# A change to a kernel

A Trainium2 kernel in raw Bass. Each change is traced through the code before it is run; then its result is given, and at the end why.

## The inputs

From the reference program:

~~~python
kernel_name = 'mk_gnn_preln_d2_gnn_r8_89a80f'
~~~

The reference program's inputs, by name, type and shape:

~~~text
x: float32 [6250, 64]
src: int32 [206250]
dst: int32 [206250]
edge_attr_64: float32 [206250, 64]
edge_weight: float32 [206250]
L0_gnn_W1: float32 [128, 64]
L0_gnn_b1: float32 [64]
L0_gnn_W2: float32 [64, 64]
L0_gnn_b2: float32 [64]
L0_gnn_U1: float32 [128, 64]
L0_gnn_c1: float32 [64]
L0_gnn_U2: float32 [64, 64]
L0_gnn_c2: float32 [64]
~~~

## The kernel

This version passes the check below. Parts that the changes do not touch are left out, as marked.

~~~python
from contextlib import ExitStack
import concourse.bass as bass
from concourse import mybir
ALU = mybir.AluOpType
ACT = mybir.ActivationFunctionType
F32 = mybir.dt.float32
I32 = mybir.dt.int32
BF16 = mybir.dt.bfloat16
F16 = mybir.dt.float16
AX_X = mybir.AxisListType.X
ds = bass.ds
P = 128
D = 64
T = 8
GE = P * T
W = 40
RING = 3
TWO = 2
NP = 125
BLK = 5
CN = NP * BLK
BC = BLK * D
# ... lines 23 to 25 left out
ROUND = 12582912.0
# ... lines 27 to 32 left out
def steps(eng, count, unroll, body):
    assert count % unroll == 0
    for slot in range(unroll):
        body(slot, slot)
    with eng.Fori(1, count // unroll) as turn:
        for slot in range(unroll):
            body(turn * unroll + slot, slot)
def piped(eng, count, unroll, stages, between=None, alone=None):
    assert count % unroll == 0
    longest = max(lag for lag, _ in stages)
    alone = alone or -(-max(longest, 1) // unroll) * unroll
    def step(c, s):
        for lag, body in stages:
            if not isinstance(c, int) or 0 <= c - lag < count:
                body(c - lag, (s - lag) % unroll)
    for c in range(alone):
        step(c, c % unroll)
    if between:
        between()
    with eng.Fori(alone // unroll, count // unroll) as turn:
        for s in range(unroll):
# ... lines 54 to 59 stand in the diff
    assert alone % unroll == 0 and alone >= longest
    def step(c, s):
        for lag, body in stages:
            if not isinstance(c, int) or 0 <= c - lag < count:
                body(c - lag, (s - lag) % unroll)
    for c in range(alone):
        step(c, c % unroll)
    with eng.Fori(alone // unroll, whole) as turn:
        for s in range(unroll):
            step(turn * unroll + s, s)
    for c in range(whole * unroll, count + longest):
        step(c, c % unroll)
def wait_step(eng, sem, g, each=1):
    if not isinstance(g, int) or g >= 0:
        eng.wait_ge(sem, (g + 1) * each)
def wait_count(eng, sem, n):
    if n > 0:
        eng.wait_ge(sem, n)
def build(nc, x, src, dst, edge_attr, edge_weight, w1, b1, w2, b2, u1, c1, u2, c2, out):
    N = x.shape[0]
    E = src.shape[0]
    NB = N // NP
    CHUNKS = NB // BLK
    FULL = E // GE
    GROUPS = FULL + 1
    OVERLAP = FULL * GE - (E - GE)
    HALF = (GROUPS // 2 + 1, GROUPS // 2 - 1)
# ... lines 87 to 91 left out
    KEYS = NB * WT
    PARAMETERS = 9
    WINDOWS = -(-N // W)
    assert GROUPS % 2 == 0 and HALF[0] % 2 == 0 and max(HALF) <= P and KEYS <= 512
    assert N == NB * NP and NB == CHUNKS * BLK and CHUNKS % 2 == 0 and FULL % RING == 0
    per_group = N * GE / E
    SUMMED = [min(GROUPS, -int(-(CN * (c + 1) + SLACK) // per_group) + 1) for c in range(CHUNKS)]
# ... lines 99 to 111 left out
    adjacency = [nc.dram_tensor(f"adjacency{h}", (HALF[h], P, ROW), F32, kind="Internal").ap() for h in range(2)]
    partial = nc.dram_tensor("partial", (BATCHES, P, COLS), F32, kind="Internal").ap()
    with ExitStack() as ctx:
# ... lines 115 to 118 left out
        def sem(name):
            return ctx.enter_context(nc.semaphore(name))
        x_all = sb("x_all", [NP, NB * D])
# ... lines 122 to 129 left out
        sq = sb("sq", [NP, 2, BC])
        nodes = sb("nodes", [P, 2 * N + W])
        hT = nodes[0:D + 1, 0:N]
        acc1 = nodes[0:D + 1, N:]
        acc2 = nodes[0:D, 0:N + W]
        t_stage = sb("t_stage", [D + 1, 2, CN])
        stage = sb("stage", [P, STAGE * ROW])
        tiles = stage[:, :].rearrange("p (s h c) -> p s h c", s=STAGE, h=NB)
        early = stage[:, 0:10 * GE].rearrange("g (k h e) -> g k h e", k=5, h=2)
        wgt_g = early[:, 0]
        dst_i = early[:, 1].bitcast(I32)
        rel_g = early[:, 1]
        src_i = early[:, 2].bitcast(I32)
        hi_g = early[:, 2]
        src_f = early[:, 3]
# ... lines 145 to 152 left out
        base = sb("base", [P, 2])
# ... lines 154 to 170 left out
        lo_g = rings[:, 0:2 * GE].rearrange("g (h e) -> g h e", h=2)
# ... lines 172 to 182 left out
        def quad(at, n):
            return bld_bf[:, 2 * at:2 * at + 4 * n].rearrange("p (e t) -> p e t", t=4)
        hot_eq = [quad(s * QW, P) for s in range(2)]
        hot_w = [[quad(2 * QW + s * (PARTS * QW + KW) + k * QW, P) for k in range(PARTS)] for s in range(2)]
        hot_key = [bld_bf[:, 2 * at:2 * at + 4 * KEYS].rearrange("p (t c) -> p t c", t=4)
                   for at in (2 * QW + PARTS * QW, 2 * QW + 2 * PARTS * QW + KW)]
# ... lines 189 to 201 left out
        w1a = sb("w1a", [D + 1, D])
# ... lines 203 to 211 left out
        ea_bank = pair[0][:, 0, :]
        q_bank = pair[0][:, 1, :]
        sum_bank = pair[1][:, 0, :]
        mid_bank = pair[1][:, 1, :]
        build_bank = [pair[2][:, 0, :], pair[2][:, 1, :], pair[3][:, 0, :]]
        u_bank = [pair[3][:, 1, 0:COLS], pair[3][:, 0, 0:COLS]]
        turn_bank = pair[2][:, 0, 0:D]
        add_bank = pair[2][0:D, 1, 0:2 * W]
        def wide(slot):
            return pair[slot][0:D, :, :].rearrange("f b n -> f (b n)")[:, 0:BLK * P].rearrange(
# ... lines 222 to 229 stand in the diff
        wgt_loaded = sem("wgt_loaded")
        par_loaded = sem("par_loaded")
        consts_set = sem("consts_set")
        iotas_set = sem("iotas_set")
        twice_made = sem("twice_made")
        pool_step = sem("pool_step")
        pe_held = sem("pe_held")
        ones_set = sem("ones_set")
        src_made = sem("src_made")
        hi_made = sem("hi_made")
        lo_made = sem("lo_made")
# ... lines 241 to 279 left out
        t1_made = sem("t1_made")
# ... lines 281 to 327 left out
        def blocks(dram, c):
            return dram[ds(c * CN, CN), :].rearrange("(b p) f -> p b f", p=NP)
        def chunked(t, c):
            return t[:, ds(c * BC, BC)]
        def by_block(ap):
            return ap.rearrange("p (b f) -> p b f", f=D)
# ... lines 334 to 337 left out
        def edge_row(place):
            return E - GE if isinstance(place, int) and place == 0 else (place - 1) * GE
        def first_of(h):
            return h * HALF[0]
        def gathered_wait(eng, g, slot, before):
            turns = -(-(before - slot) // RING) if before else 0
            if isinstance(g, int):
                eng.wait_ge(gathered[slot], (g // RING + 1 + turns) * 16 * T)
            else:
                eng.wait_ge(gathered[slot], ((g - slot) // RING + 1 + turns) * 16 * T)
        def kept_group(g):
# ... lines 349 to 371 stand in the diff
                sp.dma_start(ea_ring[:, slot, :].rearrange("p (t f) -> p t f", f=D),
                             rows_of).then_inc(ea_loaded[slot], 16)
# ... lines 374 to 380 stand in the diff
                skip = ready_for(g // 2) * BLK * GC
                sp.wait_ge(tile_kept, (g + 1) * T)
                dram, at = kept_group(g)
                sp.dma_start(dram[at, :, skip:ROW], stage[:, g % STAGE * ROW + skip:(g % STAGE + 1) * ROW]
                             ).then_inc(adj_stored[g % STAGE], 16)
            def store_partial(b):
                n = direct_upto(b)
                sp.wait_ge(direct_kept, n)
                sp.dma_start(partial[b, :, :], s_stage[:, n % 2, :]).then_inc(s_stored[n % 2], 16)
            def load_partial(b):
                n = direct_upto(b) - 1
                if n >= SLOTS:
                    sp.wait_ge(piece_used, FIRST_PIECE[b - SLOTS + 1])
                sp.dma_start(s_back[:, n % SLOTS, :], partial[b, :, :]).then_inc(s_loaded[n % SLOTS], 16)
            def load_piece(b, n, low, high):
                slot = n % PIECES
                if n >= PIECES:
                    sp.wait_ge(piece_used, n - PIECES + 1)
                width = (high - low) * BLK * GC
                dram, at = kept_group(2 * b)
                sp.dma_start(piece[:, slot, 0:2 * width].rearrange("p (g w) -> p g w", g=2),
                             dram[at:at + 2, :, low * BLK * GC:high * BLK * GC].rearrange("g p w -> p g w")).then_inc(piece_loaded[slot], 16)
            def store_out(c, slot):
                wait_step(sp, out_staged, c)
                sp.dma_start(blocks(out, c), by_block(chunked(x_all, c))).then_inc(out_stored[slot], 16)
# ... lines 406 to 417 left out
            def fast_end():
                sp.wait_ge(direct_kept, direct_upto(BATCHES - 1))
                for s in range(STAGE):
                    sp.wait_ge(adj_stored[s], 16 * len(range(s, GROUPS, STAGE)))
                for s in range(2):
                    n = direct_upto(BATCHES - 1)
                    sp.wait_ge(s_stored[s], 16 * sum(i % 2 == s for i in range(1, n + 1)))
# ... lines 425 to 435 left out
            def store_t2(c, slot):
                wait_step(sp, h2_staged, c)
                sp.dma_start(blocks(table2, c), by_block(chunked(row_all, c))).then_inc(t2_stored[slot], 16)
            sp.wait_ge(fast_made, 2)
            fast = sp.value_load(fast_i[0:1, 0:1], min_val=0, max_val=1)
            with sp.If(fast > 0):
                fast_groups()
                fast_end()
            with sp.Else():
                steps(sp, GROUPS, TWO, load_ea)
                steps(sp, CHUNKS, 2, store_t2)
                for s in range(2):
                    sp.wait_ge(t2_stored[s], 16 * CHUNKS // 2)
                steps(sp, CHUNKS, 2, store_out)
            for s in range(2):
                sp.wait_ge(t1_stored[s], 16 * CHUNKS // 2)
                sp.wait_ge(out_stored[s], 16 * CHUNKS // 2)
        @block.gpsimd
        def _(pool):
            pool.memset(eps[:, :], 1e-5).then_inc(consts_set, 1)
            pool.memset(ones[:, :], 1.0).then_inc(consts_set, 1)
# ... lines 457 to 459 left out
            pool.affine_select(out=ident[:, :], in_=ident[:, :], compare_op=ALU.not_equal, fill=1.0, base=0,
                               pattern=[[-1, P]], channel_multiplier=1).then_inc(consts_set, 1)
            pool.iota(iota[:, :], [[1, 2 * W]], base=0, channel_multiplier=0,
                      allow_small_or_imprecise_dtypes=True).then_inc(consts_set, 1)
            pool.memset(bad[:, :], 0.0).then_inc(consts_set, 1)
            pool.memset(t_stage[:, :, :], 1.0).then_inc(consts_set, 1)
            pool.dma_start(w1a[0:D, :], w1[0:D, :]).then_inc(w1_loaded, 16)
            pool.dma_start(w1a[D:D + 1, :], b1.rearrange("(o f) -> o f", o=1)).then_inc(w1_loaded, 16)
            for to, of in ((w1b2[0:D, 0:D], w1[D:2 * D, :]),
                           (w1b2[D:P, D:P], w1[D:2 * D, :]), (w2b[0:D, :], w2),
                           (w2b[D:D + 1, :], b2.rearrange("(o f) -> o f", o=1)),
                           (u1a[0:D, :], u1[0:D, :]), (u1b[:, :], u1[D:2 * D, :]), (u2_s[0:D, :], u2),
                           (u1a[D:D + 1, :], c1.rearrange("(o f) -> o f", o=1)),
                           (u2_s[D:D + 1, :], c2.rearrange("(o f) -> o f", o=1))):
                pool.dma_start(to, of).then_inc(par_loaded, 16)
            for t in (t_base, t_max, t_min):
                pool.memset(t[:, :, :], 0.0).then_inc(consts_set, 1)
            pool.memset(base[:, :], 0.0).then_inc(consts_set, 1)
            pool.iota(least[:, :], [[HALF[0], 2]], base=-1, channel_multiplier=1,
                      allow_small_or_imprecise_dtypes=True).then_inc(consts_set, 1)
# ... lines 480 to 516 stand in the diff
                        out=rows[:, slot, t, :], out_offset=None, in_=table,
                        in_offset=bass.IndirectOffsetOnAxis(ap=idx[:, g, t:t + 1], axis=0),
                    ).then_inc(gathered[slot], 16)
            def gather1(g):
                if g >= RING:
                    pool.wait_ge(pre_made, g - RING + 1)
                gather(table1, g, g % RING)
            def gather2(g):
                if g >= RING:
                    pool.wait_ge(group_done, GROUPS + g - RING + 1)
# ... lines 527 to 533 stand in the diff
            for g in range(GROUPS):
                gather1(g)
            pool.wait_ge(pre_made, GROUPS)
            pool.wait_ge(fast_made, 2)
            fast = pool.value_load(fast_i[0:1, 0:1], min_val=0, max_val=1)
            with pool.If(fast > 0):
                pool.nop()
            with pool.Else():
                for s in range(2):
                    pool.wait_ge(t2_stored[s], 16 * CHUNKS // 2)
                for g in range(GROUPS):
                    gather2(g)
        @block.scalar
        def _(act):
            def square(n):
                def body(c, slot):
                    wait_step(act, ln_cent, c + (n - 1) * CHUNKS)
                    act.activation(sq[:, slot, :], chunked(cent, c), ACT.Square).then_inc(ln_sq, 1)
                return body
            def root(n):
                def body(c, slot):
                    wait_step(act, ln_var, c + (n - 1) * CHUNKS)
# ... lines 556 to 567 stand in the diff
                wait_step(act, t1_made, c)
                act.copy(chunked(row_all, c), tall(slot)).then_inc(t1_staged, 1)
            def keep(j, to):
                h, q = j // 2 % 2, j % 2
                g0, n = first_of(h), HALF[h]
                act.wait_ge(table_turned, j + 1)
                act.copy(to[:, g0:g0 + n, 4 * q:4 * q + 4].rearrange("p g t -> p t g"),
                         pair[3][:, j % 2, :].rearrange("p (t g) -> p t g", g=P)[:, :, 0:n]).then_inc(kept_act, 1)
# ... lines 576 to 582 stand in the diff
                keep(j, wgt)
            act.wait_ge(base_turned, 2)
            for h in range(2):
                last = act.copy(base_row[:, first_of(h):first_of(h) + HALF[h]],
                                pair[3][0:1, 1, h * P:h * P + HALF[h]])
            last.then_inc(base_made, 1)
            for h in range(2):
                b0, n = first_of(h) // 2, HALF[h] // 2
                act.wait_ge(cols_turned, h + 1)
                turned = pair[2][:, h, 0:HALF[h]].rearrange("c (b o) -> c b o", o=2)
                for o in range(2):
                    last = act.copy(node_off[o * D:(o + 1) * D, b0:b0 + n], turned[o * D:(o + 1) * D, :, o])
            last.then_inc(cols_kept, 1)
            def keep_eaT(g, slot, bank):
                wait_step(act, ea_turned, g)
                wait_step(act, q_made, g - TWO)
                act.copy(eaT[:, slot, :, :].rearrange("p a e -> p (a e)"), bank).then_inc(eaT_kept, 1)
# ... lines 600 to 603 left out
            def keep_tile(g, t):
# ... lines 605 to 609 left out
                act.copy(tiles[:, g % STAGE, :, t * WT:(t + 1) * WT],
                         build_bank[i % 3][:, 0:KEYS].rearrange("p (h w) -> p h w", w=WT)).then_inc(tile_kept, 1)
            def keep_partial(b):
# ... lines 613 to 616 left out
                act.copy(s_stage[:, n % 2, :], u_bank[0]).then_inc(direct_kept, 1)
            def relu_g(c, half):
                cols = (0, SPLIT * NP) if half == 0 else (SPLIT * NP, CN)
                act.wait_ge(g_made, 2 * c + half + 1)
                wait_count(act, up_made, c)
                act.activation(t_stage[0:D, 0, cols[0]:cols[1]], mid_bank[0:D, 0:cols[1] - cols[0]],
                               ACT.Relu).then_inc(g_staged, 1)
            def clear_sums(c):
                last = N + W if c == CHUNKS - 1 else (c + 1) * CN
                act.wait_ge(g_made, 2 * c + 2)
                act.activation(acc2[:, c * CN:last], ones[0:D, 0:1].to_broadcast([D, last - c * CN]), ACT.Copy,
                               scale=0.0).then_inc(acc2_cleared, 1)
            def fast_groups():
# ... lines 630 to 632 left out
                for s in range(GROUPS + 6):
# ... lines 634 to 645 left out
                    for c in range(CHUNKS):
# ... lines 647 to 652 left out
                        if s == SUMMED[c] + 3:
                            square(2)(c, 0)
                        if s == SUMMED[c] + 4:
                            root(2)(c, 0)
            def keep_u(b):
# ... lines 658 to 661 left out
                act.copy(u_side[:, b % 2, :].rearrange("p (g c) -> p g c", g=2)[:, :, 0:GC],
                         u_bank[b % 2].rearrange("p (g c) -> p g c", g=2)).then_inc(u_kept, 1)
            def keep_turned(b):
                act.wait_ge(u_turned, b + 1)
                wait_count(act, f_made, b - 1)
                act.copy(u_turn[:, b % 2, :], turn_bank).then_inc(u_turn_kept, 1)
# ... lines 668 to 673 left out
            def stage_g(c, slot):
                wait_step(act, g_made, c)
                wait_step(act, up_made, c - 2)
                act.activation(t_stage[0:D, slot, :].rearrange("f (b n) -> f b n", n=NP),
                               wide(slot)[:, :, 0:NP], ACT.Relu).then_inc(g_staged, 1)
            def stage_a(c, slot):
                wait_step(act, a_turned, c - 2)
                act.copy(t_stage[0:D, slot, :], acc2[:, ds(c * CN, CN)]).then_inc(a_staged, 1)
# ... lines 682 to 688 left out
            with act.Else():
# ... lines 690 to 692 left out
                piped(act, CHUNKS, 2, ((0, stage_g), (2, root(2)), (1, square(2))))
# ... lines 694 to 697 left out
                steps(act, CHUNKS, 2, stage_a)
        @block.tensor
        def _(pe):
            def hold():
                pe.sem_inc(pe_held, 1)
            pe.wait_ge(consts_set, 6)
            def turn_half(j):
                h, q = j // 2 % 2, j % 2
                n = HALF[h]
                of = (src_f, lo_g, wgt_g, key_g, rel_g)[j // 4]
                for t in range(4 * q, 4 * q + 4):
                    last = pe.transpose(pair[3][:, j % 2, (t % 4) * P:(t % 4) * P + n],
                                        of[0:n, h, t * P:(t + 1) * P], ident[0:n, 0:n])
                last.then_inc(table_turned, 1)
            def turn_sources():
                for j in range(4):
                    pe.wait_ge(src_made, j // 2 + 1)
                    if j >= 2:
                        pe.wait_ge(kept_act, j - 1)
                    turn_half(j)
            def turn_h(c, slot):
                wait_step(pe, h_staged, c)
                wait_step(pe, hT_staged, c - 2)
                hold()
                for b in range(BLK):
                    last = pe.transpose(wide(slot)[:, b, 0:NP], h_stage[:, slot, b * D:(b + 1) * D],
                                        ident[0:NP, 0:NP])
                last.then_inc(h_turned, 1)
# ... lines 726 to 744 stand in the diff
            pe.transpose(pair[3][0:D, 0, 0:D + 1], w2b[:, :], ident[0:D + 1, 0:D + 1]).then_inc(w2_turned, 1)
            pe.wait_ge(w2_kept, 1)
            pe.matmul(pair[3][0:D + 1, 1, 0:D], w2bT[:, :], u1b[:, :], start=True, stop=True).then_inc(w2u_made, 1)
            pe.wait_ge(w2u_kept, 1)
            pe.wait_ge(bad_made, 3)
            pe.matmul(pair[3][:, 0, 0:2 * T + 2], ones[:, :], bad[:, :], start=True, stop=True).then_inc(bad_summed, 1)
            pe.wait_ge(cols_made, 1)
            pe.wait_ge(t1_staged, CHUNKS)
            for h in range(2):
                n = HALF[h]
                pe.transpose(pair[2][:, h, 0:n], t_cols[0:n, h, :], ident[0:n, 0:n]).then_inc(cols_turned, 1)
            pe.wait_ge(base_set, 1)
            for h in range(2):
                pe.transpose(pair[3][0:1, 1, h * P:h * P + HALF[h]], base[0:HALF[h], h:h + 1],
                             ident[0:HALF[h], 0:HALF[h]]).then_inc(base_turned, 1)
# ... lines 760 to 770 left out
            pe.wait_ge(ones_set, 1)
            pe.wait_ge(consts_set, 15)
            pe.wait_ge(fast_made, 2)
            fast = pe.value_load(fast_i[0:1, 0:1], min_val=0, max_val=1)
            def turn_ea(g, slot, bank):
                pe.wait_ge(ea_loaded[slot], g // TWO * 16 + 16) if isinstance(g, int) else \
                    pe.wait_ge(ea_loaded[slot], (g - slot) // TWO * 16 + 16)
                for a in range(T // 2):
                    last = pe.transpose(bank[:, a * P:(a + 1) * P],
                                        ea_ring[:, slot, a * P:(a + 1) * P], ident[:, :])
                last.then_inc(ea_turned, 1)
            def make_q(g, slot, bank):
                wait_step(pe, eaT_kept, g)
                for a in range(T // 2):
                    last = pe.matmul(bank[:, a * P:(a + 1) * P], eaT[:, slot, a, :], w1b2[:, :],
                                     start=True, stop=True)
                last.then_inc(q_made, 1)
            def segment(out, lhs, slot, hot_slot, m):
                for t in range(T):
                    last = pe.matmul(out[0:m, 0:W], lhs[:, slot, t, 0:m], hot[:, hot_slot, t, :],
                                     start=(t == 0), stop=(t == T - 1))
                return last
# ... lines 793 to 797 left out
            def build_tile(g, t):
# ... lines 799 to 803 left out
                for k in range(PARTS):
                    last = pe.matmul(build_bank[i % 3][:, 0:KEYS], hot_w[q % 2][k][:, :, u], hot_key[q % 2][:, u, :],
                                     start=(k == 0), stop=(k == PARTS - 1))
                last.then_inc(tile_built, 1)
            def direct(b, half):
                many = ready_for(b) * BLK
                low, high = (0, many // 2) if half == 0 else (many // 2, many)
# ... lines 811 to 815 left out
                for h in range(low, high):
                    last = pe.matmul(half_of(u_bank[0], h), h2[:, h * D:(h + 1) * D], tiles[0:NP, slot:slot + 2, h, :],
                                     start=(h < 2), stop=(h >= many - 2))
                if half == 1:
                    last.then_inc(direct_done, 1)
            def make_g(c, half):
                cols = (0, SPLIT * NP) if half == 0 else (SPLIT * NP, CN)
# ... lines 823 to 827 left out
                for w, of in ((u1a, hT), (w2u, acc1)):
                    last = pe.matmul(mid_bank[0:D, 0:cols[1] - cols[0]], w[:, :],
                                     of[:, c * CN + cols[0]:c * CN + cols[1]], start=(w is u1a), stop=(w is w2u))
                last.then_inc(g_made, 1)
            def make_up(c):
                pe.wait_ge(g_staged, 2 * c + 2)
                for b in range(BLK):
                    last = pe.matmul(mid_bank[0:NP, b * D:(b + 1) * D], t_stage[:, 0, b * NP:(b + 1) * NP],
                                     u2_s[:, :], start=True, stop=True)
                last.then_inc(up_made, 1)
# ... lines 838 to 867 left out
            def multiply(b):
# ... lines 869 to 875 left out
                for i, (low, high) in enumerate(pieces(b)):
# ... lines 877 to 883 left out
                    for h in range(low * BLK, high * BLK):
                        last = pe.matmul(half_of(bank, h), h2[:, h * D:(h + 1) * D], held[:, :, h - low * BLK, :],
                                         start=(not begun and h < 2), stop=(h >= NB - 2))
                    last.then_inc(piece_used, 1)
# ... lines 888 to 897 left out
            def turn_sums(c):
                pe.wait_ge(acc2_added, 2 * (LAST_BATCH[c] + 1))
                wait_count(pe, out_staged, c)
                for b in range(BLK):
                    n0 = c * CN + b * NP
                    last = pe.transpose(mid_bank[0:NP, b * D:(b + 1) * D], acc2[:, n0:n0 + NP], ident[0:D, 0:D])
                last.then_inc(a_turned, 1)
# ... lines 905 to 936 left out
            def slow_g(c, slot):
                wait_step(pe, g_staged, c - 2)
                for b0, nb in ((0, 4), (4, 1)):
                    for w, of in ((u1a, hT), (w2u, acc1)):
                        last = pe.matmul(wide(slot)[:, b0:b0 + nb, 0:NP], w[:, :],
                                         of[:, ds(c * CN + b0 * NP, nb * NP)].rearrange("f (b n) -> f b n", n=NP),
                                         start=(w is u1a), stop=(w is w2u))
                last.then_inc(g_made, 1)
            def slow_up(c, slot):
                wait_step(pe, g_staged, c)
                wait_step(pe, x1_made, c - 2)
                for b in range(BLK):
                    last = pe.matmul(tall(slot)[:, b * D:(b + 1) * D], t_stage[:, slot, b * NP:(b + 1) * NP],
                                     u2_s[:, :], start=True, stop=True)
                last.then_inc(up_made, 1)
            def slow_out(c, slot):
# ... lines 953 to 955 left out
                for b in range(BLK):
                    last = pe.transpose(tall(slot)[:, b * D:(b + 1) * D], t_stage[0:D, slot, b * NP:(b + 1) * NP],
                                        ident[0:D, 0:D])
                last.then_inc(a_turned, 1)
# ... lines 960 to 962 left out
            with pe.Else():
                in_turns(pe, GROUPS, TWO, ((3, slow1), (0, slow_turn), (1, slow_q)), ALONE)
                pe.wait_ge(turn_made, 1)
                piped(pe, CHUNKS, 2, ((0, slow_g), (1, slow_up)))
                steps(pe, FULL, RING, slow2)
                slow2(FULL, 0)
                steps(pe, CHUNKS, 2, slow_out)
        @block.vector
        def _(dve):
            def centre(n):
                def body(c, slot):
                    k = c + (n - 1) * CHUNKS
                    dve.tensor_reduce(of_chunk(row_sum, c), by_block(chunked(x_all, c)), AX_X,
                                      ALU.add).then_inc(ln_sum, 1)
                    wait_step(dve, ln_sum, k)
                    dve.tensor_scalar(of_chunk(mean, c), of_chunk(row_sum, c), 1.0 / D, None,
                                      ALU.mult).then_inc(ln_mean, 1)
                    wait_step(dve, ln_mean, k)
                    dve.tensor_tensor(by_block(chunked(cent, c)), by_block(chunked(x_all, c)),
                                      spread(of_chunk(mean, c), D), ALU.subtract).then_inc(ln_cent, 1)
                return body
            def variance(n):
                def body(c, slot):
                    wait_step(dve, ln_sq, c + (n - 1) * CHUNKS)
                    dve.tensor_reduce(of_chunk(var, c), by_block(sq[:, slot, :]), AX_X, ALU.add).then_inc(ln_var, 1)
                return body
            def normalise(n, c, to, staged):
                k = c + (n - 1) * CHUNKS
                wait_step(dve, ln_std, k)
                dve.reciprocal(of_chunk(rstd, c), of_chunk(std, c)).then_inc(ln_rstd, 1)
                wait_step(dve, ln_rstd, k)
                dve.scalar_tensor_tensor(out=by_block(to), in0=by_block(chunked(cent, c)), scalar=0.0,
                                         in1=spread(of_chunk(rstd, c), D), op0=ALU.max,
                                         op1=ALU.mult).then_inc(staged, 1)
# ... lines 997 to 1009 stand in the diff
                dve.tensor_copy(base[0:n, h:h + 1], dst_i[0:n, h, 0:1]).then_inc(base_begun, 1)
            for h in range(2):
                n = HALF[h]
                dve.wait_ge(t_base_made, h + 1)
                dve.tensor_tensor(tiled(key_g[0:n, h, :]), tiled(dst_i[0:n, h, :]), spread(t_base[0:n, h, :], P),
                                  ALU.subtract).then_inc(t_rel_made, 1)
            for h in range(2):
                n = HALF[h]
                dve.wait_ge(t_rel_made, h + 1)
# ... lines 1019 to 1021 left out
            for h in range(2):
                dve.tensor_scalar(t_off[:, h, :], t_base[:, h, :], base[:, h:h + 1], None,
                                  ALU.subtract).then_inc(t_off_made, 1)
            dve.tensor_scalar(least[:, :], least[:, :], per_group, SLACK - 1.0, ALU.mult,
                              ALU.subtract).then_inc(least_made, 1)
# ... lines 1027 to 1029 left out
            dve.tensor_tensor(t_end[:, :, :], t_off[:, :, :], t_max[:, :, :], ALU.add).then_inc(t_off_made, 1)
            dve.wait_ge(t_bad_made, 1)
            dve.scalar_tensor_tensor(out=t_bad[:, :, :], in0=t_max[:, :, :], scalar=WT - 0.5, in1=t_bad[:, :, :],
                                     op0=ALU.is_gt, op1=ALU.add).then_inc(t_bad_made, 1)
            for h in range(2):
                for o in range(2):
                    dve.tensor_tensor(t_cols[:, h, o * D:o * D + GC].rearrange("g (t w) -> g t w", w=WT),
                                      spread(t_off[:, h, :], WT),
                                      col_off[:, o, :].rearrange("g (t w) -> g t w", w=WT),
                                      ALU.add)
            dve.nop().then_inc(cols_made, 1)
            dve.wait_ge(t_bad_made, 2)
            dve.scalar_tensor_tensor(out=t_bad[:, :, :], in0=t_off[:, :, :], scalar=0.0, in1=t_bad[:, :, :],
                                     op0=ALU.is_lt, op1=ALU.add).then_inc(t_bad_made, 1)
            dve.wait_ge(least_made, 1)
            for h in range(2):
                n = HALF[h]
                dve.tensor_tensor(bad[0:n, 2 * T + h:2 * T + h + 1], base[0:n, h:h + 1], least[0:n, h:h + 1],
                                  ALU.is_lt).then_inc(bad_made, 1)
            dve.wait_ge(t_bad_made, 3)
            dve.wait_ge(t_off_made, 3)
# ... lines 1051 to 1056 stand in the diff
                dve.scalar_tensor_tensor(out=key_g[0:n, h, :], in0=hi_g[0:n, h, :], scalar=float(WT),
                                         in1=key_g[0:n, h, :], op0=ALU.mult, op1=ALU.add
                                         ).then_inc(key_masked if h else key_made, 1)
                if h == 0:
                    dve.wait_ge(key_made, 1)
                    dve.memset(key_g[0:1, 0, 0:OVERLAP], FAR).then_inc(key_masked, 1)
            dve.wait_ge(w2_turned, 1)
            dve.tensor_copy(w2bT[:, :], pair[3][0:D, 0, 0:D + 1]).then_inc(w2_kept, 1)
            dve.wait_ge(w2u_made, 1)
            dve.tensor_copy(w2u[:, :], pair[3][0:D + 1, 1, 0:D]).then_inc(w2u_kept, 1)
            dve.wait_ge(bad_summed, 1)
            dve.tensor_reduce(bad_all[:, :], pair[3][:, 0, 0:2 * T + 2], AX_X, ALU.add).then_inc(bad_counted, 1)
            dve.wait_ge(bad_counted, 1)
            dve.tensor_scalar(fast_f[:, :], bad_all[:, :], 0.5, None, ALU.is_lt).then_inc(fast_made, 1)
            dve.wait_ge(fast_made, 1)
            dve.tensor_copy(fast_i[:, :], fast_f[:, :]).then_inc(fast_made, 1)
            dve.tensor_scalar(base[:, :], base[:, :], fast_f[:, :], None, ALU.mult).then_inc(base_set, 1)
            dve.tensor_tensor(twice[:, :], ident[:, 0:D], ident[:, D:P], ALU.add).then_inc(twice_made, 1)
            dve.wait_ge(base_set, 1)
            for h in range(2):
                n = HALF[h]
                dve.tensor_scalar(rel_g[0:n, h, :], dst_i[0:n, h, :], base[0:n, h:h + 1], None,
                                  ALU.subtract).then_inc(rel_masked if h else rel_made, 1)
# ... lines 1080 to 1082 left out
            def keep(j, to):
                h, q = j // 2 % 2, j % 2
                g0, n = first_of(h), HALF[h]
                dve.wait_ge(table_turned, j + 1)
                dve.tensor_copy(to[:, g0:g0 + n, 4 * q:4 * q + 4].rearrange("p g t -> p t g"),
# ... lines 1088 to 1095 left out
            dve.tensor_tensor(w_left, wgt, part[0][:, :, :], ALU.subtract).then_inc(w_split, 1)
# ... lines 1097 to 1099 left out
            dve.tensor_tensor(w_left, w_left, part[1][:, :, :], ALU.subtract).then_inc(w_split, 1)
# ... lines 1101 to 1106 left out
            dve.wait_ge(consts_set, 15)
# ... lines 1108 to 1113 left out
            def at_group(table, g):
                return table[:, g, :] if isinstance(g, int) else table[:, ds(g, 1), :].rearrange("p o t -> p (o t)")
            def add_product(g, place, bank):
# ... lines 1117 to 1120 left out
                dve.tensor_tensor(pre[:, slot, :, :], rows[:, place % RING, :, :],
                                  bank.rearrange("p (t f) -> p t f", f=D), ALU.add).then_inc(pre_made, 1)
# ... lines 1123 to 1126 left out
            def add_sums(g):
# ... lines 1128 to 1131 left out
                dve.tensor_tensor(to, to, sum_bank[0:D + 1, 0:W], ALU.add).then_inc(acc_added, 1)
            def make_quad(q):
# ... lines 1134 to 1140 left out
                for k in range(PARTS):
                    last = dve.tensor_tensor(hot_w[q % 2][k], hot_eq[q % 2], over(part[k][:, g, t:t + 4], P), ALU.mult)
                last.then_inc(quad_made, 1)
            def add_up(c, up):
                wait_step(dve, up_made, c)
                dve.tensor_tensor(chunked(x_all, c), chunked(x_all, c), up, ALU.add).then_inc(x1_made, 1)
                wait_step(dve, x1_made, c)
            def stage_h2(c, slot):
                normalise(2, c, chunked(row_all, c), h2_staged)
            def fast_groups():
                make_quad(0)
                make_quad(1)
                for s in range(GROUPS + 6):
# ... lines 1154 to 1161 left out
                    for c in range(CHUNKS):
                        if s == SUMMED[c] + 3:
                            add_up(c, mid_bank[0:NP, 0:BC])
                            centre(2)(c, 0)
                        if s == SUMMED[c] + 4:
                            variance(2)(c, 0)
                        if s == SUMMED[c] + 5:
                            stage_h2(c, 0)
            def put(b):
                for o in range(2):
# ... lines 1172 to 1176 left out
                    dve.tensor_tensor(to, to, add_bank[:, o * W:(o + 1) * W], ALU.add).then_inc(acc2_added, 1)
            def fast_end():
# ... lines 1179 to 1181 left out
                for i in range(BATCHES + 4):
# ... lines 1183 to 1188 left out
                    for c in range(CHUNKS):
                        if i == LAST_BATCH[c] + 3:
                            dve.wait_ge(a_turned, c + 1)
                            dve.tensor_tensor(chunked(x_all, c), chunked(x_all, c), mid_bank[0:NP, 0:BC],
                                              ALU.add).then_inc(out_staged, 1)
            def windows(acc, m, g, done, weigh):
                n0 = (g + done) * WINDOWS
                dve.tensor_copy(key_now[:, :], at_group(rel, g)).then_inc(key_moved, 1)
                moved0 = (g + done) * (WINDOWS + 1)
                with dve.Fori(0, WINDOWS) as k:
# ... lines 1199 to 1201 left out
                    dve.wait_ge(whot_made, n0 + k + 1)
                    if weigh:
                        dve.tensor_tensor(hot[:, 0, :, :], hot[:, 0, :, :], over_window(at_group(wgt, g)),
                                          ALU.mult).then_inc(whot_weighed, 1)
                    dve.tensor_scalar(key_now[:, :], key_now[:, :], -float(W), None,
                                      ALU.add).then_inc(key_moved, 1)
                    dve.wait_ge(wseg_made, n0 + k + 1)
                    to = acc[:, ds(k * W, W)]
                    dve.tensor_tensor(to, to, pair[3][0:m, 0, 0:W], ALU.add).then_inc(wacc_added, 1)
                    dve.wait_ge(wacc_added, n0 + k + 1)
# ... lines 1212 to 1218 left out
            def slow_up(c, slot):
                add_up(c, tall(slot))
            def slow_out(c, slot):
                wait_step(dve, a_turned, c)
                dve.tensor_tensor(chunked(x_all, c), chunked(x_all, c), tall(slot),
                                  ALU.add).then_inc(out_staged, 1)
# ... lines 1225 to 1227 left out
            with dve.Else():
                in_turns(dve, GROUPS, TWO * RING, ((3, slow1),), ALONE)
                dve.nop().then_inc(turn_made, 1)
                piped(dve, CHUNKS, 2, ((2, variance(2)), (1, slow_up), (1, centre(2)), (2, stage_h2)), alone=4)
                dve.wait_ge(acc2_cleared, 1)
                steps(dve, FULL, RING, slow2)
                slow2(FULL, 0)
                dve.nop().then_inc(turn_made, 1)
                steps(dve, CHUNKS, 2, slow_out)
_INS = ['x', 'src', 'dst', 'edge_attr_64', 'edge_weight', 'L0_gnn_W1', 'L0_gnn_b1', 'L0_gnn_W2', 'L0_gnn_b2',
# ... lines 1238 to 1254 left out
~~~

## The check

Each version is built for the chip and then run in the instruction-level simulator with its race detector on. The run must end, and the outputs must be finite and agree with the reference within bounds. A version can fail by a data race, a semaphore race, a deadlock, NaN or inf, wrong values, a read of memory that it has not written, or a refusal by the build. The simulator fills memory that was never written with NaN and refuses most reads of bytes that still belong to an earlier tile.

## Change 1, to the kernel above

~~~diff
--- before.py
+++ after.py
@@ -54,6 +54,13 @@
             step(turn * unroll + s, s)
     for c in range(count, count + longest):
         step(c, c % unroll)
+def unrolled(count, stages, at, between):
+    for c in range(count + max(lag for lag, _ in stages)):
+        if c == at:
+            between()
+        for lag, body in stages:
+            if 0 <= c - lag < count:
+                body(c - lag, (c - lag) % 2)
 def in_turns(eng, count, unroll, stages, alone):
     longest = max(lag for lag, _ in stages)
     whole = count // unroll
@@ -222,8 +229,7 @@
                 "f (b n) -> f b n", n=P)
         def tall(slot):
             return pair[2][0:NP, slot, 0:BC]
-        x_begun = sem("x_begun")
-        x_loaded = sem("x_loaded")
+        x_loaded = [sem(f"x_loaded{c}") for c in range(CHUNKS)]
         w1_loaded = sem("w1_loaded")
         src_loaded = sem("src_loaded")
         dst_loaded = sem("dst_loaded")
@@ -349,23 +355,22 @@
             return (adjacency[0], g) if g < HALF[0] else (adjacency[1], g - HALF[0])
         def half_of(bank, i):
             return bank[i % 2 * D:(i % 2 + 1) * D, :]
+        def load_x(eng, c):
+            eng.dma_start(by_block(chunked(x_all, c)), blocks(x, c)).then_inc(x_loaded[c], 16)
+        def load_groups(eng, tile, dram, loaded):
+            split = (HALF[0] - 1) * GE
+            for h, g0, n, start in ((0, 1, HALF[0] - 1, 0), (1, 0, HALF[1], split)):
+                many = n // 16 * 16
+                of = dram[start:start + n * GE].rearrange("(g e) -> g e", e=GE)
+                eng.dma_start(tile[g0:g0 + many, h, :], of[0:many, :]).then_inc(loaded, 16)
+                eng.dma_start(tile[g0 + many:g0 + n, h, :], of[many:n, :]).then_inc(loaded, 16)
+            eng.dma_start(tile[0:1, 0, :], dram[E - GE:E].rearrange("(o e) -> o e", o=1)).then_inc(loaded, 16)
         block = ctx.enter_context(nc.Block())
         @block.sync
         def _(sp):
             for c in range(0, CHUNKS, 2):
-                sp.dma_start(by_block(x_all[:, c * BC:(c + 2) * BC]),
-                             x[c * CN:(c + 2) * CN, :].rearrange("(b p) f -> p b f", p=NP)
-                             ).then_inc(x_loaded if c else x_begun, 16)
-            def load_groups(tile, dram, loaded):
-                sp.dma_start(tile[0:1, 0, :], dram[E - GE:E].rearrange("(o e) -> o e", o=1)).then_inc(loaded, 16)
-                split = (HALF[0] - 1) * GE
-                sp.dma_start(tile[1:HALF[0], 0, :],
-                             dram[0:split].rearrange("(g e) -> g e", e=GE)).then_inc(loaded, 16)
-                sp.dma_start(tile[0:HALF[1], 1, :],
-                             dram[split:FULL * GE].rearrange("(g e) -> g e", e=GE)).then_inc(loaded, 16)
-            load_groups(src_i, src, src_loaded)
-            load_groups(dst_i, dst, dst_loaded)
-            load_groups(wgt_g, edge_weight, wgt_loaded)
+                load_x(sp, c)
+            load_groups(sp, dst_i, dst, dst_loaded)
             def load_ea(g, slot):
                 wait_step(sp, ea_turned, g - TWO)
                 rows_of = edge_attr[ds(edge_row(g), GE), :].rearrange("(t p) f -> p t f", p=P)
@@ -374,7 +379,8 @@
             def store_t1(c, slot):
                 wait_step(sp, t1_staged, c)
                 sp.dma_start(blocks(table1, c), by_block(chunked(row_all, c))).then_inc(t1_stored[slot], 16)
-            steps(sp, CHUNKS, 2, store_t1)
+            for c in range(CHUNKS):
+                store_t1(c, c % 2)
             for s in range(2):
                 sp.wait_ge(t1_stored[s], 16 * CHUNKS // 2)
             def store_adjacency(g):
@@ -480,37 +486,32 @@
             pool.memset(t_cols[:, :, :], FAR).then_inc(consts_set, 1)
             pool.iota(col_off[:, :, :], [[W, 2], [0, T], [1, WT]], base=0, channel_multiplier=0,
                       allow_small_or_imprecise_dtypes=True).then_inc(consts_set, 1)
-            pool.wait_ge(src_loaded, 48)
-            for h in range(2):
-                n = HALF[h]
-                pool.tensor_copy(src_f[0:n, h, :], src_i[0:n, h, :]).then_inc(src_made, 1)
-            for h in range(2):
-                n = HALF[h]
-                pool.wait_ge(src_made, h + 1)
-                pool.tensor_scalar(hi_g[0:n, h, :], src_f[0:n, h, :], (NP - 1) / 2.0, 1.0 / NP, ALU.subtract,
-                                   ALU.mult).then_inc(hi_made, 1)
-            for h in range(2):
-                n = HALF[h]
-                pool.wait_ge(hi_made, h + 1)
-                pool.tensor_scalar(hi_g[0:n, h, :], hi_g[0:n, h, :], ROUND, None, ALU.add).then_inc(hi_made, 1)
-            for h in range(2):
-                n = HALF[h]
-                pool.wait_ge(hi_made, h + 3)
-                pool.tensor_scalar(hi_g[0:n, h, :], hi_g[0:n, h, :], -ROUND, None, ALU.add).then_inc(hi_made, 1)
-            for h in range(2):
-                n = HALF[h]
-                pool.wait_ge(hi_made, h + 5)
-                pool.tensor_scalar(lo_g[0:n, h, :], hi_g[0:n, h, :], -float(NP), None, ALU.mult).then_inc(lo_made, 1)
-            for h in range(2):
-                n = HALF[h]
-                pool.wait_ge(lo_made, h + 1)
-                pool.tensor_tensor(lo_g[0:n, h, :], lo_g[0:n, h, :], src_f[0:n, h, :], ALU.add).then_inc(lo_made, 1)
+            pool.wait_ge(consts_set, 13)
+            pool.memset(hT[D:D + 1, :], 1.0).then_inc(ones_set, 1)
+            pool.wait_ge(ones_set, 1)
             pool.memset(acc1[:, :], 0.0).then_inc(consts_set, 1)
             pool.memset(hid[:, :, :, D:D + 1], 1.0).then_inc(consts_set, 1)
             pool.iota(iota_key[:, :], [[1, KEYS]], base=0, channel_multiplier=0,
                       allow_small_or_imprecise_dtypes=True).then_inc(iotas_set, 1)
             pool.iota(iota_lo[:, :, :], [[1, P], [0, 4]], base=0, channel_multiplier=0,
                       allow_small_or_imprecise_dtypes=True).then_inc(iotas_set, 1)
+            pool.wait_ge(src_loaded, 80)
+            for h in range(2):
+                n = HALF[h]
+                pool.tensor_copy(src_f[0:n, h, :], src_i[0:n, h, :]).then_inc(src_made, 1)
+            for h in range(2):
+                n = HALF[h]
+                pool.wait_ge(src_made, h + 1)
+                pool.tensor_scalar(hi_g[0:n, h, :], src_f[0:n, h, :], (NP - 1) / 2.0, 1.0 / NP, ALU.subtract,
+                                   ALU.mult).then_inc(hi_made, 1)
+            for h in range(2):
+                n = HALF[h]
+                pool.wait_ge(hi_made, h + 1)
+                pool.tensor_scalar(hi_g[0:n, h, :], hi_g[0:n, h, :], ROUND, None, ALU.add).then_inc(hi_made, 1)
+            for h in range(2):
+                n = HALF[h]
+                pool.wait_ge(hi_made, h + 3)
+                pool.tensor_scalar(hi_g[0:n, h, :], hi_g[0:n, h, :], -ROUND, None, ALU.add).then_inc(hi_made, 1)
             def gather(table, g, slot):
                 for t in range(T):
                     pool.indirect_dma_start(
@@ -527,7 +528,7 @@
                 gather(table2, g, g % RING)
             pool.wait_ge(consts_set, 15)
             pool.wait_ge(iotas_set, 2)
-            pool.memset(hT[D:D + 1, :], 1.0).then_inc(ones_set, 1)
+            pool.wait_ge(ones_set, 1)
             pool.wait_ge(kept_act, 4)
             for s in range(2):
                 pool.wait_ge(t1_stored[s], 16 * CHUNKS // 2)
@@ -556,12 +557,14 @@
                     act.activation(of_chunk(std, c), of_chunk(var, c), ACT.Sqrt, bias=eps[0:NP, :],
                                    scale=1.0 / D).then_inc(ln_std, 1)
                 return body
+            load_groups(act, src_i, src, src_loaded)
+            for c in range(1, CHUNKS, 2):
+                load_x(act, c)
+            load_groups(act, wgt_g, edge_weight, wgt_loaded)
             act.wait_ge(consts_set, 1)
             act.activation(fast_f[0:NP, :], eps[0:NP, :], ACT.Sqrt)
             def stage_hT(c, slot):
                 wait_step(act, h_turned, c)
-                wait_step(act, t1_made, c - 2)
-                act.copy(t_stage[0:D, slot, :].rearrange("f (b n) -> f b n", n=NP), wide(slot)[:, :, 0:NP])
                 act.copy(hT[0:D, ds(c * CN, CN)].rearrange("f (b n) -> f b n", n=NP),
                          wide(slot)[:, :, 0:NP]).then_inc(hT_staged, 1)
             def stage_t1(c, slot):
@@ -576,7 +579,7 @@
             def keep_sources():
                 for j in range(4):
                     keep(j, idx)
-            piped(act, CHUNKS, 2, ((1, root(1)), (0, square(1)), (2, stage_hT), (3, stage_t1)), keep_sources, 8)
+            unrolled(CHUNKS, ((1, root(1)), (0, square(1)), (2, stage_hT), (3, stage_t1)), 6, keep_sources)
             for j in range(4, 8):
                 keep(j, lo)
             for j in range(8, 12):
@@ -726,19 +729,21 @@
             def make_t1(c, slot):
                 wait_step(pe, hT_staged, c)
                 wait_step(pe, t1_staged, c - 2)
-                if isinstance(c, int) and c == 0:
+                if c == 0:
                     pe.wait_ge(w1_loaded, 32)
+                    pe.wait_ge(ones_set, 1)
                 for b in range(BLK):
-                    last = pe.matmul(tall(slot)[:, b * D:(b + 1) * D], t_stage[:, slot, b * NP:(b + 1) * NP],
-                                     w1a[:, :], start=True, stop=True)
+                    n0 = c * CN + b * NP
+                    last = pe.matmul(tall(slot)[:, b * D:(b + 1) * D], hT[:, n0:n0 + NP], w1a[:, :],
+                                     start=True, stop=True)
                 last.then_inc(t1_made, 1)
-            piped(pe, CHUNKS, 2, ((0, turn_h), (1, make_t1)), turn_sources, 6)
+            unrolled(CHUNKS, ((0, turn_h), (1, make_t1)), 4, turn_sources)
             for j in range(4, 12):
                 pe.wait_ge(kept_act, j - 1)
                 if j < 8:
-                    pe.wait_ge(lo_made, 3 + (j - 4) // 2)
+                    pe.wait_ge(lo_made, 1 + (j - 4) // 2)
                 else:
-                    pe.wait_ge(wgt_loaded, 48)
+                    pe.wait_ge(wgt_loaded, 80)
                 turn_half(j)
             pe.wait_ge(kept_act, 12)
             pe.wait_ge(par_loaded, 16 * PARAMETERS)
@@ -997,13 +1002,14 @@
             def stage_h(c, slot):
                 wait_step(dve, h_turned, c - 2)
                 normalise(1, c, h_stage[:, slot, :], h_staged)
-            dve.wait_ge(x_begun, 16)
-            piped(dve, CHUNKS, 2, ((1, variance(1)), (0, centre(1)), (1, stage_h)),
-                  lambda: dve.wait_ge(x_loaded, 16 * (CHUNKS // 2 - 1)))
+            def centre_x(c, slot):
+                dve.wait_ge(x_loaded[c], 16)
+                centre(1)(c, slot)
+            unrolled(CHUNKS, ((1, variance(1)), (0, centre_x), (1, stage_h)), 0, lambda: None)
             def tiled(ap):
                 return ap.rearrange("g (t e) -> g t e", t=T)
-            dve.wait_ge(consts_set, 12)
-            dve.wait_ge(dst_loaded, 48)
+            dve.wait_ge(consts_set, 13)
+            dve.wait_ge(dst_loaded, 80)
             for h in range(2):
                 n = HALF[h]
                 dve.tensor_copy(t_base[0:n, h, :], tiled(dst_i[0:n, h, :])[:, :, 0]).then_inc(t_base_made, 1)
@@ -1051,6 +1057,11 @@
             dve.scalar_tensor_tensor(out=bad[:, 0:2 * T].rearrange("g (h t) -> g h t", t=T), in0=t_end[:, :, :],
                                      scalar=W - 0.5, in1=t_bad[:, :, :], op0=ALU.is_gt,
                                      op1=ALU.add).then_inc(bad_made, 1)
+            for h in range(2):
+                n = HALF[h]
+                dve.wait_ge(hi_made, 5 + h)
+                dve.scalar_tensor_tensor(out=lo_g[0:n, h, :], in0=hi_g[0:n, h, :], scalar=-float(NP),
+                                         in1=src_f[0:n, h, :], op0=ALU.mult, op1=ALU.add).then_inc(lo_made, 1)
             for h in range(2):
                 n = HALF[h]
                 dve.wait_ge(hi_made, 5 + h)
~~~

### Trace

1. Hunks in diff order.
- `unrolled`: new Python helper, slot `(c - lag) % 2`, callback at `c == at`.
- Semaphores: `x_begun` and `x_loaded` become the list `x_loaded[c]`.
- `load_x` and `load_groups`: shared helpers, five DMAs per table. SP loads even chunks of `x_all` and `dst_i`.
- `store_t1`: Python loop over the same body.
- Pool: `hT[D:D+1]` memset and its `ones_set` increment move earlier, with `consts_set` 13 waited first. `acc1`, `hid` and the iotas move before the source arithmetic. The `lo_g` operations go, and `src_loaded` is awaited at 80.
- ACT: issues `src_i`, odd `x` chunks and `wgt_g`. `stage_hT` loses its `t_stage` copy and its `t1_made` wait. `keep_sources` sits at 6.
- PE: `make_t1` reads `hT`, `turn_sources` sits at 4, and `lo_made`/`wgt_loaded` thresholds change.
- DVE: `centre_x`, waits of 13 and 80, and `lo_g` by `scalar_tensor_tensor`.

2. Does `unrolled` preserve the stage order? For `CHUNKS` chunks and maximum lag 3, trips run from 0 to CHUNKS+2, and the guard `0 <= c - lag < count` drops absent bodies. Trip 0 runs only lag 0, a middle trip runs all stages in the listed order, and the last ACT trip runs only `stage_t1(CHUNKS-1)`. The slot is the parity of the body's own index, as `(s - lag) % 2` gave. The helper closes.

3. Do the loads cover all rows? Let H be HALF[0]. The first half writes partitions 1 to H-1 from elements 0 to (H-1)*GE. The second starts at `split` and has HALF[1] rows; H-1+HALF[1] = GROUPS-1 = FULL, so it ends at FULL*GE. The single row 0 takes `E - GE` to E. For illustration, H=60 gives n=59, many=48 and rest 11, then n=58, many=48 and rest 10. Five completions give 80. H-1 is odd and so never a multiple of 16. HALF[1] = HALF[0] - 2 is even, so it could be one; here E = 206250 gives HALF[1] = 100, which leaves no empty DMA. The partial partition ranges start in dim 0, and all source runs are contiguous, as the DMA needs.

4. Can 80 be met too early? The Trainium skill (DMA page) warns that intermediate counts mix DMAs in flight. Here `src_loaded`, `dst_loaded` and `wgt_loaded` each have exactly five increments of 16 in the printed code, and each printed wait asks for the total. No subset reaches 80. For `x`, each `x_loaded[c]` has one DMA and `dve.wait_ge(x_loaded[c], 16)`. Even and odd chunks together cover all c. Column ranges `c * BC` are disjoint, and the rearrangement of `blocks(x, c)` is the same (b, p) order as before. This answers both completeness and early wakeup.

5. Is `hT` fully present when PE reads it? `make_t1(c)` uses partitions 0 to 64 and columns c*CN+b*NP for NP=125. ACT writes partitions 0 to 63 of all CN columns and increments `hT_staged`; PE waits `hT_staged` >= c+1. Partition 64 is written by `pool.memset(hT[D:D + 1, :], 1.0).then_inc(ones_set, 1)`, and PE waits `ones_set` 1 at c=0. `w1a` is awaited at 32. The operand shapes are [65,125] and [65,64], with output [125,64]: legal K, M and N, and both SBUF inputs start at partition 0. The read closes.

6. Was the removed `t1_made` wait protecting anything still live? It protected `t_stage[:, slot]`, which this phase no longer writes or reads. Each `hT` chunk has its own columns. The PSUM source `wide(slot)` is protected by `wait_step(pe, hT_staged, c - 2)`: for c=2, `hT_staged` >= 1. `tall(slot)` is protected by `t1_staged` at c-2, and ACT reads it after `t1_made`. Those are pairs 0, 1 and 2; source turning uses pair 3. Later `t_stage` writers keep their order after the Pool memset through PE's `consts_set` 6 wait and later PE semaphores. No lost WAR appears.

7. Do the callbacks at 4 and 6 deadlock? PE before its callback has done `turn_h` 0..3 and `make_t1` 0..2. ACT trips 0..5 need squares through 5, roots through 4, `stage_hT` through 3 and `stage_t1` through 2. The last two need exactly `h_turned` 4 and `t1_made` 3, already issued by PE. DVE trip 5 does `variance(4)` and `centre_x(5)` before `stage_h(4)`; trip 4's `stage_h(3)` needs `ln_std` 4, which ACT trip 4 gives before its `square(4)`. ACT therefore reaches `keep_sources`. PE's j=2 waits for `kept_act` 1 after two turns, and j=3 for 2. Neither asks for a later normalise chunk. For the last trips, `make_t1(CHUNKS-1)` waits for a copy ACT issues before the matching `stage_t1`. No cycle.

8. Do the two slots of `sq` and `h_stage` still survive? `square(c)` writes after `ln_cent` c+1. DVE issues `variance(c-1)` before `centre(c)`, so the old slot reader `variance(c-2)` is earlier still; the Trainium skill gives VectorE strict FIFO and its held-instruction rules, while the actual cross-engine edge is the increment on the later centring instruction. `root(c-1)` has also waited `ln_var` for chunk c-1 before `square(c)`. `stage_h(c)` waits for `h_turned` c-1 before replacing slot c%2. Both stay protected.

9. Does moving Pool initialisation disturb constants? The visible increments are eps, ones, affine, iota, bad and t_stage (6), three tables (9), base, least, t_cols and col_off (13), acc1 and hid (15). This matches every printed threshold. Pool's wait for 13 has all thirteen producers ahead of it. `hT` row 64 in columns 0:N is disjoint from `acc1` in columns N: and from ACT's partitions 0:D. Pool waits `ones_set` before `acc1`. DVE's 13 covers `col_off`.

10. Is `lo_g` computed once and in time? Pool makes `hi_made` 1,2 by scaling, 3,4 by adding ROUND and 5,6 by subtracting it. DVE waits 5+h, then computes hi*(-NP)+src. These are exact small integers in fp32. `src_f` was complete before `hi_made`, which derives from it. All operands are SBUF and start at partition 0, the arrangement that avoids the VectorE quadrant hazard. `hi_g` is only read again for the key, so the calculation does not lose it.

11. Do `lo_g` consumers match? DVE makes two `lo_made` increments. PE's j=4,5 wait for 1, and j=6,7 for 2, matching h=0,0,1,1. In the printed lines before this calculation DVE waits on its own tables, the constants and Pool; PE-dependent waits `w2_turned` and `bad_summed` come later, so PE waiting here forms no printed cycle. Other users in omitted lines cannot be checked.

12. Could delayed `lo_g` overwrite a ring? Its `rings` neighbours are left out. The later edge loads follow `fast_made`, behind `bad_summed`, behind PE's `kept_act` 12, so DVE's writes and PE's transposes finish first. `gather1` starts with `kept_act` 4; where `rows` lies is not printed. PE's reads of `lo_g` at j=5..7 were already past that threshold, so the lifetime beyond it is not new.

13. Are new resources legal? Loads from SP and ACT are plain same-dtype DMA on HWDGE, which the Trainium skill allows. The semaphore list grows by CHUNKS-2; the total cannot be formed with declarations left out, and of the 256 on the core some are reserved. No SBUF allocation grows.

14. No printed failure follows. The riskiest new access is PE's direct 65-partition `hT` read, closed by `wait_step(pe, hT_staged, c)` and `pe.wait_ge(ones_set, 1)`. Residual risks are omitted semaphore users and hidden aliases. The forecast is a pass.

Verdict before the run: it passes the check (chance of passing: 86 in 100).

### Result

The version passed the check.

## Why change 1 passed

A near version failed with a data race:

~~~text
RaceCondition: Serialization hazard (Pool instruction with Q7 core 4 writing SBUF partitions 64-79 then Pool instruction with Q7 core 0 writing SBUF partitions 64-79): the earlier instruction is Pool instruction #31 and engine Pool is only synchronized with Pool instructions through #8 when the current instruction issues; two Q7 cores both reading, or both writing, the same 16 SBUF partitions at the same time can corrupt data and hang the Pool engine (seen on trn2 hardware). Make the Pool engine wait for the earlier instruction's completion before it issues the current one.
Earlier instruction:
[cut]
~~~

From that version to this one:

~~~diff
--- before.py
+++ after.py
@@ -487,5 +487,7 @@
             pool.iota(col_off[:, :, :], [[W, 2], [0, T], [1, WT]], base=0, channel_multiplier=0,
                       allow_small_or_imprecise_dtypes=True).then_inc(consts_set, 1)
+            pool.wait_ge(consts_set, 13)
             pool.memset(hT[D:D + 1, :], 1.0).then_inc(ones_set, 1)
+            pool.wait_ge(ones_set, 1)
             pool.memset(acc1[:, :], 0.0).then_inc(consts_set, 1)
             pool.memset(hid[:, :, :, D:D + 1], 1.0).then_inc(consts_set, 1)
@@ -1007,5 +1009,5 @@
             def tiled(ap):
                 return ap.rearrange("g (t e) -> g t e", t=T)
-            dve.wait_ge(consts_set, 12)
+            dve.wait_ge(consts_set, 13)
             dve.wait_ge(dst_loaded, 80)
             for h in range(2):
@@ -1059,4 +1061,9 @@
                 n = HALF[h]
                 dve.wait_ge(hi_made, 5 + h)
+                dve.scalar_tensor_tensor(out=lo_g[0:n, h, :], in0=hi_g[0:n, h, :], scalar=-float(NP),
+                                         in1=src_f[0:n, h, :], op0=ALU.mult, op1=ALU.add).then_inc(lo_made, 1)
+            for h in range(2):
+                n = HALF[h]
+                dve.wait_ge(hi_made, 5 + h)
                 dve.scalar_tensor_tensor(out=key_g[0:n, h, :], in0=hi_g[0:n, h, :], scalar=float(WT),
                                          in1=key_g[0:n, h, :], op0=ALU.mult, op1=ALU.add
@@ -1065,9 +1072,4 @@
                     dve.wait_ge(key_made, 1)
                     dve.memset(key_g[0:1, 0, 0:OVERLAP], FAR).then_inc(key_masked, 1)
-            for h in range(2):
-                n = HALF[h]
-                dve.wait_ge(src_made, h + 1)
-                dve.scalar_tensor_tensor(out=lo_g[0:n, h, :], in0=hi_g[0:n, h, :], scalar=-float(NP),
-                                         in1=src_f[0:n, h, :], op0=ALU.mult, op1=ALU.add).then_inc(lo_made, 1)
             dve.wait_ge(w2_turned, 1)
             dve.tensor_copy(w2bT[:, :], pair[3][0:D, 0, 0:D + 1]).then_inc(w2_kept, 1)
~~~

The place most easily broken is the early `pool.memset(hT[D:D + 1, :], 1.0)`. Its operand starts at partition 64 (D = 64), so core 0 writes there. Pool instructions just before it, such as the `t_cols` memset or the `col_off` iota, likely start at partition 0, and in them core 4 writes partitions 64-79. Program order does not hold one core behind another.

The near version lacked both waits around the memset. Its message names core 4 writing 64-79 and then core 0 writing 64-79. It says Pool was synchronized only through #8 while the earlier instruction was #31. That points to the `hT` memset as the later one. #31 is likely one of the initialisers before it; the message does not name it.

`pool.wait_ge(consts_set, 13)` closes this pair: the printed increments before it are 6 + 3 + 4 = 13, ending with `col_off`. The mirrored pair, core 0 of the `hT` memset and then core 4 of the `acc1` memset, is held by `pool.wait_ge(ones_set, 1)`; that pair alone was not run.

The rule comes from the message; the GPSIMD page says consecutive Pool instructions are not a barrier between cores. Before change 1 the memset stood behind `pool.wait_ge(consts_set, 15)` and `pool.wait_ge(iotas_set, 2)`.

On a chip. No chip run of this version is shown, and a pass in the simulator leaves that open.

The trace in hindsight. Step 9 touched both deciding waits but argued from thresholds and disjoint bytes, and never named the core hazard; step 14 ranked the `hT` read by PE as riskiest instead.

Step 11 is false in placing the "PE-dependent waits" later: `stage_h` already waits on `h_turned`, up to CHUNKS - 2, before `lo_g`. PE issues those turns before j = 4, so no cycle forms.

Step 12 rested on left-out lines and missed that the `lo_g` write, now on DVE, is no longer ahead of `gather1` in Pool's queue. The result settles that for the simulator only, and the semaphore total and the DMA shapes for the build.

To carry over. When a Pool instruction whose operand starts at a partition other than 0 is moved beside Pool instructions starting at 0, map each core to its partitions and check for a completion wait on both sides, even where the bytes are disjoint.
